# A change to a kernel

A Trainium2 kernel in raw Bass. Each change is traced through the code before it is run; then its result is given, and at the end why.

## The inputs

From the reference program:

~~~python
kernel_name = 'mk_seq_postln_d1_jaxref_r8_45ca34'
_drawn_inputs = setup_inputs
def setup_inputs(seed: int=0):
    np.random.seed(seed)
    _w = jnp.asarray
    def _L0_attn_setup():
        import jax, jax.numpy as jnp
        import numpy as np
        D_MODEL = 128
        NUM_HEADS = 16
        D_HEAD = D_MODEL // NUM_HEADS
        LAMBDA_INIT = 0.8
        EPS = 1e-05
        B, N = (4, 128)
        key = jax.random.key(seed)
        ks = jax.random.split(key, 10)
        w_scale = 1.0 / np.sqrt(D_MODEL)
        d2 = 2 * D_HEAD * NUM_HEADS
        return {'X': jax.random.normal(ks[0], (B, N, D_MODEL), jnp.float32), 'Wq': jax.random.normal(ks[1], (d2, D_MODEL), jnp.float32) * w_scale, 'Wk': jax.random.normal(ks[2], (d2, D_MODEL), jnp.float32) * w_scale, 'Wv': jax.random.normal(ks[3], (d2, D_MODEL), jnp.float32) * w_scale, 'Wo': jax.random.normal(ks[4], (D_MODEL, d2), jnp.float32) * w_scale, 'lq1': jax.random.normal(ks[5], (NUM_HEADS, D_HEAD), jnp.float32), 'lk1': jax.random.normal(ks[6], (NUM_HEADS, D_HEAD), jnp.float32), 'lq2': jax.random.normal(ks[7], (NUM_HEADS, D_HEAD), jnp.float32), 'lk2': jax.random.normal(ks[8], (NUM_HEADS, D_HEAD), jnp.float32), 'rms_scale': jnp.ones((2 * D_HEAD,), jnp.float32)}
    _L0_attn_in = _L0_attn_setup()
    def _L0_ffn_setup():
        import jax, jax.numpy as jnp
        import numpy as np
        key = jax.random.key(seed)
        k0, k1, k2, k3 = jax.random.split(key, 4)
        B, S, D, F, E = (8, 256, 128, 256, 8)
        x = jax.random.normal(k0, (B, S, D), dtype=jnp.float32)
        Wg = jax.random.normal(k1, (D, E), dtype=jnp.float32) * 0.02
        W1 = jax.random.normal(k2, (E, D, F), dtype=jnp.float32) * 0.02
        W2 = jax.random.normal(k3, (E, F, D), dtype=jnp.float32) * 0.02
        return {'x': x, 'Wg': Wg, 'W1': W1, 'W2': W2}
    _L0_ffn_in = _L0_ffn_setup()
    _d = {'L0_attn_X': _L0_attn_in['X'], 'L0_attn_Wq': _L0_attn_in['Wq'], 'L0_attn_Wk': _L0_attn_in['Wk'], 'L0_attn_Wv': _L0_attn_in['Wv'], 'L0_attn_Wo': _L0_attn_in['Wo'], 'L0_attn_lq1': _L0_attn_in['lq1'], 'L0_attn_lk1': _L0_attn_in['lk1'], 'L0_attn_lq2': _L0_attn_in['lq2'], 'L0_attn_lk2': _L0_attn_in['lk2'], 'L0_attn_rms_scale': _L0_attn_in['rms_scale'], 'L0_ffn_Wg': _L0_ffn_in['Wg'], 'L0_ffn_W1': _L0_ffn_in['W1'], 'L0_ffn_W2': _L0_ffn_in['W2']}
    _x0 = _d['L0_attn_X']
    _d['L0_attn_X'] = jax.random.normal(jax.random.fold_in(jax.random.key(seed), 1), (2, 1024, 128), dtype=_x0.dtype)
    del _x0
    return _d
def setup_inputs(seed=0):
    import zlib
    import numpy as np
    out = dict(_drawn_inputs(seed))
    spreads = {'L0_attn_rms_scale': (1.0, 0.2)}
    factors = {'L0_ffn_Wg': 8.0, 'L0_ffn_W1': 8.0, 'L0_ffn_W2': 8.0}
    for name, (base, spread) in spreads.items():
        noise = np.random.default_rng([zlib.crc32(name.encode()), seed]).standard_normal(out[name].shape)
        drawn = base * np.exp(spread * noise) if base else spread * noise
        out[name] = jnp.asarray(drawn.astype(out[name].dtype))
    for name, factor in factors.items():
        out[name] = (out[name] * factor).astype(out[name].dtype)
    return out
~~~

## The kernel

This version passes the check below. Parts that the changes do not touch are left out, as marked.

~~~python
from contextlib import ExitStack
import concourse.bass as bass
from concourse import mybir
ALU = mybir.AluOpType
ACT = mybir.ActivationFunctionType
AX = mybir.AxisListType
F32 = mybir.dt.float32
BF16 = mybir.dt.bfloat16
I32 = mybir.dt.int32
B, N, D = 2, 1024, 128
H, DH = 16, 8
E, F = 8, 256
T = B * N
CAP = T // E
LAMBDA_INIT, EPS = 0.8, 1e-5
SCALE = float(DH) ** -0.5
P = 128
BANK = 512
NT = N // P
TT = T // P
MAPS = 4
GB = 2 * H // MAPS
G = B * GB
ROWS = 9 * DH
SROWS = ROWS + 2
NBUF = 3
NRING = 4
NRING_B = 3
NSLOT = 6
COLS = 4
MAX_TILES = [7, 6, 4, 5, 0, 3, 1, 2]
FIRST_TILES = [3, 0, 1, 2, 7, 6, 4, 5]
SHIFT_LAG = 6
PIECE = 256
LEAD, LAG = 0.3, 0.26
FAR = 1 << 40
MAP_ORDER = (0, 2, 1, 3)
def taken(c0, c1):
    if c1 - c0 == MAPS:
        return slice(0, MAPS), [(c, c) for c in MAP_ORDER]
    if c1 - c0 == 2:
        return slice(c0 // 2, MAPS, 2), [(c0 // 2 + 2 * k, k) for k in range(2)]
    return slice(MAP_ORDER[c0], MAP_ORDER[c0] + 1), [(MAP_ORDER[c0], 0)]
def mirrored(c):
    return c // 2 == 1
def spans(lo, hi):
    out = []
    while lo < hi:
        end = min(hi, (lo // BANK + 1) * BANK)
        out.append((lo, end))
        lo = end
    return out
LOAD_INC = 6 * 16
N_SMALL = P // (2 * DH) + 9
N_QK = B * 2 * 2 * 2
N_FIRST_QK = 4
N_EARLY_QK = 5
N_PROJ = N_QK + TT
PROJ_BANKS = 4
PROJ_FIRST = 9
PROJ_EVERY = 2
PROJ_ORDER = list(range(PROJ_FIRST)) + [i + d for i in range(PROJ_FIRST, N_QK) for d in (0, N_QK - PROJ_FIRST)] + list(range(2 * N_QK - PROJ_FIRST, N_PROJ))
STORED = [range(N_FIRST_QK), range(N_FIRST_QK, 6), range(6, 11), range(11, N_QK)]
SLOT_STORES = {1: 1, 2: 2, 4: 3}
WARM = 9
N_BITS = 30
SEARCH = N_BITS // 2
QUADS = TT // 4
HALF_Q = QUADS // B
N_HID = E * 2 * QUADS
Y_SOON = 3
Y_BLOCKS = [(4 * q, 4 * q + 4) for q in range(QUADS - 1)] + [(TT - 4, TT - 1), (TT - 1, TT)]
Y_UNITS = [(j, e) for j in range(len(Y_BLOCKS)) for e in range(E)]
Y_BANKS = [3, 4, 0, 5, 6, 7]
def max_units(tiles):
    out = []
    for i in tiles:
        for n, (a, z) in enumerate(spans(0, P * (i + 1))):
            maps = max(1, 1 << (BANK // (z - a)).bit_length() - 1)
            out += [(i, n, c, c + min(maps, MAPS), a, z) for c in range(0, MAPS, min(maps, MAPS))]
    return out
def holds_diagonal(unit):
    return unit[-1] > P * unit[0]
TILES = [(0, s) for s in range(NT // 2)] + [(1, s) for s in range(NT)]
NTILE = len(TILES)
def tile_span(j):
    half, s = TILES[j]
    return max(P * s, BANK * half), BANK * (half + 1)
def masked(j):
    return tile_span(j)[0] == P * TILES[j][1]
def tile_of(unit):
    return TILES.index((unit[3] // BANK, unit[0]))
def score_units(j):
    a, z = tile_span(j)
    maps = min(MAPS, max(1, 1 << (BANK // (z - a)).bit_length() - 1))
    return [(TILES[j][1], c, c + maps, a, z) for c in range(0, MAPS, maps)]
def pieces(j):
    a, z = tile_span(j)
    step_by = PIECE if TILES[j][1] else BANK
    return [(lo, min(lo + step_by, z)) for lo in range(a, z, step_by)]
def width(unit):
    return (unit[-1] - unit[-2]) * (unit[-3] - unit[-4])
MAX_ITEMS = [max_units(MAX_TILES if g else FIRST_TILES) for g in range(G)]
N_SCORE = [len(score_units(j)) for j in range(NTILE)]
def plan():
# ... lines 106 to 109 left out
    for g in range(G):
        at = 0
        for unit in MAX_ITEMS[g]:
            streams["a"].append((g - 1 - LEAD + at / total, "max", g, unit))
            at += width(unit) + 62
    rows = [i for i, x in enumerate(streams["a"]) if x[3] == MAX_ITEMS[x[2]][-1]]
    for g in reversed(range(G)):
        at = min(rows[g] + 1 + (SHIFT_LAG if g else 1), len(streams["a"]))
# ... lines 118 to 120 left out
    for g in range(G):
        at = 0
        for j in range(NTILE):
            mine = score_units(j)
            for k, unit in enumerate(mine):
                streams["b"].append((g + (at + sizes[j] * k / len(mine)) / total, "score", g, unit))
            cut = pieces(j)
            for k, span in enumerate(cut):
                streams["p"].append((g + LAG + (at + sizes[j] * k / len(cut)) / total, "product", g, (j, span)))
            at += sizes[j]
# ... lines 131 to 141 left out
    def dense_step():
        nonlocal dve
        name, q = steps.pop(0)
        dve = max(dve, now + fill) + {"heads": 1300, "project": 2150, "x1": 650, "logits": 250}[name]
        dense_at[name, q] = dve + 100
        if (name, q) == ("project", HALF_Q - 1):
            dve += 2500
            for k in range(HALF_Q):
                dve += 1250
                dense_at["normal", k] = dve + 100
    def dense_ready():
        name, q = steps[0]
        if name == "heads":
            return dense_at.get(("heads", q - 1) if q else ("begin", 0), FAR)
        if name == "project":
            return max(dense_at["heads", q], dense_at["project", q - 1] if q else 0)
        return dense_at["normal" if name == "x1" else "x1", q]
# ... lines 159 to 173 left out
    def after_mask():
        nonlocal pool
        if stages and stages[0][0] <= pool:
            _, g, k = stages.pop(0)
            pool += (1060, 850, 735)[k]
            pool_order.append(("norm", g, k))
            if k < 2:
                stages.insert(0, (pool + 100, g, k + 1))
# ... lines 182 to 202 left out
    def flush_copies(start):
        nonlocal act
        while copies and copies[0][0] <= start:
            at, g, half = copies.pop(0)
            act = max(act, at) + 477
            act_order.append(("copy", g, half))
            copied[g, half] = act + 130
            if half:
                outs.extend([(act + 130 + wake, g, 0), (act + 130 + wake, g, 1)])
# ... lines 212 to 304 left out
PE_ORDER, DVE_ORDER, ACT_ORDER, POOL_ORDER = plan()
A_PLACE, A_LAST, B_THROUGH, B_OUT = {}, {}, {}, {}
# ... lines 307 to 329 left out
def build(nc, X, XT, WqT, WkT, WvT, WoT, lq1, lk1, lq2, lk2, rms, Wg, W1, W2, c_ident, c_causal, c_same, c_before,
          c_weight, c_step, c_causal2, c_ident2, c_keep, out):
    parts_dram = nc.dram_tensor("parts", (2, 3, G * MAPS * DH, N), BF16).ap()
    first_dram = nc.dram_tensor("first", (3, 2, 2, MAPS * DH, BANK), BF16).ap()
    ctx = ExitStack()
    with ctx:
        def sb(name, shape, dt=F32):
            return ctx.enter_context(nc.sbuf_tensor(name, shape, dt))
        def sem(name):
            return ctx.enter_context(nc.semaphore(name))
        x_tok = sb("x_tok", [P, TT, D])
        xT = sb("xT", [P, T])
# ... lines 342 to 352 left out
        before = sb("before", [P, P])
# ... lines 354 to 365 left out
        def operand(whole, first, g, rows, c, a, z):
            if g:
                return whole[g % NBUF][0:rows, c, a:z]
            at = (a // BANK * MAPS + c) * BANK
            return first[0:rows, at + a % BANK:at + a % BANK + z - a]
        p_at = NBUF * nq
        probs = [arena[:, p_at + k * nq // 2:p_at + (k + 1) * nq // 2].rearrange("p (c n) -> p c n", c=MAPS) for k in range(NSLOT)]
        group_sb = a_b[:, 2 * nq:2 * nq + 3 * BANK].rearrange("p (r n) -> p r n", r=3)
# ... lines 374 to 377 left out
        rest = sb("rest", [P, 2, BANK])
# ... lines 379 to 396 left out
        def m_part(r):
            return m_parts[:, r, :].rearrange("p (h z) -> p h z", z=3 * m_half)[:, :, 0:m_half]
# ... lines 399 to 435 left out
        bank = [ctx.enter_context(nc.psum_tensor(f"bank{i}", [P, BANK], F32)) for i in range(8)]
# ... lines 437 to 451 left out
        s_pool_const = sem("s_pool_const")
        s_proj = sem("s_proj")
        s_gproj = sem("s_gproj")
        s_hi = sem("s_hi")
        s_rest = sem("s_rest")
        s_mid = sem("s_mid")
        s_lo = sem("s_lo")
        s_block = sem("s_block")
        s_brest = sem("s_brest")
# ... lines 461 to 493 left out
        s_prob = sem("s_prob")
        s_prt = sem("s_prt")
        s_count = sem("s_count")
        s_total = sem("s_total")
        s_tie = sem("s_tie")
        s_tiesum = sem("s_tiesum")
        s_selt = sem("s_selt")
        s_sel = sem("s_sel")
        s_gate = sem("s_gate")
        s_hid = sem("s_hid")
        s_gelu = sem("s_gelu")
        s_y = sem("s_y")
        s_yacc = sem("s_yacc")
        s_var = sem("s_var")
        s_std = sem("s_std")
        s_final = sem("s_final")
        s_out = sem("s_out")
        block = ctx.enter_context(nc.Block())
        def proj_bank(i):
            return bank[NRING + PROJ_ORDER.index(i) % PROJ_BANKS]
        def heads_bank(q):
            return 3 if q == 3 else 0
        def project_bank(q):
            return 0 if q == 3 else 2
        def x1_bank(q):
            return q % HALF_Q + q // HALF_Q
        def logits_bank(q):
            return 2 + q // HALF_Q
        def first_q_rows(h, r):
            rows, at, width, part = slice(3 * r * DH, 3 * (r + 1) * DH), h * MAPS * BANK, MAPS * BANK, 4 * MAPS * DH * BANK
            src = bass.AP(first_dram.tensor, r * part + h * DH * width, [[width, DH], [0, 3], [1, width]])
            return first_q[rows, at:at + width], src
        def first_k_rows(h, r):
            rows, at, width, part = slice(3 * r * DH, 3 * (r + 1) * DH), h * MAPS * BANK, MAPS * BANK, 4 * MAPS * DH * BANK
            src = bass.AP(first_dram.tensor, (2 + h) * DH * width, [[width, DH], [part, 3], [1, width]])
            return first_k[rows, at:at + width], src
        @block.sync
        def _(sp):
            sp.dma_start(xT[:, 0:BANK], XT[:, 0:BANK]).then_inc(s_x, 16)
            sp.dma_start(wq[:, :], WqT).then_inc(s_x, 16)
            sp.dma_start(xT[:, BANK:N], XT[:, BANK:N]).then_inc(s_xrest, 16)
            sp.wait_ge(s_x, 16 * 2)
            sp.dma_start(xT[:, N:T], XT[:, N:T]).then_inc(s_x2, 16)
            sp.dma_start(wv[:, :], WvT).then_inc(s_x2, 16)
            sp.dma_start(causal[:, BANK - P:BANK], c_causal).then_inc(s_masks, 16)
            sp.dma_start(ident[:, :], c_ident).then_inc(s_masks, 16)
            def store_first(r):
                sp.dma_start(first_dram[r].rearrange("q h f n -> (q h f) n"), group_sb[:, r, :]).then_inc(s_first[r], 16)
            def store(u):
                b, half, t0, qk = u // 8, u // 4 % 2, u // 2 % 2 * BANK, u % 2
                p0 = MAPS * DH if u < N_FIRST_QK else 0
                f0 = (2 * b + half) * P
                sp.dma_start(parts_dram[qk, :, f0 + p0:f0 + P, t0:t0 + BANK].rearrange("r p n -> p r n"),
                             part_sb[u][p0:P, :, :]).then_inc(s_stored[[u in x for x in STORED].index(True)], 16)
            def load(g):
                buf, row, group, part = g % NBUF, MAPS * N, MAPS * DH * N, G * MAPS * DH * N
                for r in range(3):
                    rows = slice(3 * r * DH, 3 * (r + 1) * DH)
                    q_src = bass.AP(parts_dram.tensor, g * group + r * part, [[row, DH], [0, 3], [1, row]])
                    k_src = bass.AP(parts_dram.tensor, g * group + 3 * part, [[row, DH], [part, 3], [1, row]])
                    sp.dma_start(q_op[buf][rows, :, :].rearrange("p c n -> p (c n)"), q_src).then_inc(s_load[buf], 16)
                    sp.dma_start(k_op[buf][rows, :, :].rearrange("p c n -> p (c n)"), k_src).then_inc(s_load[buf], 16)
            def shift(g):
                sp.wait_ge(s_afree, A_PLACE["shift", g] + 1)
                for r in range(2):
                    sp.dma_start(a_b[ROWS + r:ROWS + r + 1, g % NBUF * nq:(g % NBUF + 1) * nq].rearrange("a (x q) -> a x q", q=P),
                                 mT[r * MAPS * NT:(r + 1) * MAPS * NT, :]).then_inc(s_shift, 16)
            for r, done in enumerate((s_hi, s_mid, s_lo)):
                sp.wait_ge(done, 1)
                store_first(r)
            sp.wait_ge(s_pool_const, 1)
            for r in range(2):
                sp.wait_ge(s_first[r], 16)
                sp.dma_start(*first_q_rows(0, r)).then_inc(s_half[0], 16)
            sp.wait_ge(s_first[2], 16)
            for r in range(3):
                sp.dma_start(*first_k_rows(0, r)).then_inc(s_half[0], 16)
            sp.dma_start(*first_q_rows(0, 2)).then_inc(s_half[0], 16)
            for r in range(3):
                sp.dma_start(*first_q_rows(1, r)).then_inc(s_half[1], 16)
                sp.dma_start(*first_k_rows(1, r)).then_inc(s_half[1], 16)
            sp.dma_start(identb2[:, :].bitcast(I32), c_ident2).then_inc(s_mirror, 16)
            sp.dma_start(keep, c_keep).then_inc(s_mirror, 16)
            for m, v in enumerate((lq1, lk1, lq2, lk2)):
                sp.dma_start(lvec[:, m, :, :].rearrange("p h d -> p (h d)"),
                             v.rearrange("(a h) d -> a (h d)", a=1).partition_broadcast(P)).then_inc(s_lam, 16)
            for u in range(N_EARLY_QK):
                sp.wait_ge(s_lo, u + 2)
                store(u)
            sp.wait_ge(s_stored[0], 16 * len(STORED[0]))
            load(1)
            for u in range(N_EARLY_QK, N_QK):
                sp.wait_ge(s_blo, u - N_EARLY_QK + 1)
                store(u)
            shift(0)
            load(2)
            for k in range(1, len(STORED)):
                sp.wait_ge(s_stored[k], 16 * len(STORED[k]))
            small = [(rmscol[2 * DH * r:2 * DH * (r + 1), :], rms.rearrange("(n a) -> n a", a=1)) for r in range(P // (2 * DH))]
            small += [(same[:, :], c_same), (before[:, :], c_before),
                      (wo[:, :, :], WoT.rearrange("(a p) n -> p a n", p=P)), (wg[:, :], Wg),
                      (w1[:, :, :], W1.rearrange("e p f -> p e f")),
                      (w2[:, :, :, :], W2.rearrange("e (a p) n -> p e a n", p=P)),
                      (x_tok[:, :, :], X.rearrange("b (t p) d -> p (b t) d", p=P)),
                      (weight[:, :, :], c_weight.unsqueeze(0).partition_broadcast(P)),
                      (change[:, :, :], c_step.unsqueeze(0).partition_broadcast(P))]
# ... lines 600 to 602 left out
            for g in range(2, G):
# ... lines 604 to 606 left out
                shift(g)
            for j, (t0, t1) in enumerate(Y_BLOCKS):
                sp.wait_ge(s_final, j + 1)
                b, n0 = t0 // NT, t0 % NT * P
# ... lines 611 to 614 left out
        def _(pool):
# ... lines 616 to 623 left out
            def block_low(k):
                pool.wait_ge(s_bmid, k + 1)
                nc.gpsimd.tensor_tensor(out=part_sb[N_EARLY_QK + k][:, 2, :], in0=block_sb[:, k % 6, :],
                                        in1=part_sb[N_EARLY_QK + k][:, 1, :], op=ALU.subtract).then_inc(s_blo, 1)
            for k in range(N_QK - N_EARLY_QK):
                pool.wait_ge(s_block, k + 1)
                nc.gpsimd.tensor_tensor(out=block_sb[:, k % 6, :], in0=block_sb[:, k % 6, :],
                                        in1=part_sb[N_EARLY_QK + k][:, 0, :], op=ALU.subtract).then_inc(s_brest, 1)
                if k >= 1:
                    block_low(k - 1)
            block_low(N_QK - N_EARLY_QK - 1)
            pool.wait_ge(s_vcopy, TT)
            nc.gpsimd.tensor_copy(v_grp[:, 0, :, :, 0:2 * DH], v_all[:, 0, :, :, :]).then_inc(s_vgrp, 1)
            def waited(s, value):
                pool.wait_ge(s, value)
                pool.sem_inc(s_seen, 1)
            def over_sums(g):
                if g:
                    waited(s_ochain, 3 * g)
                waited(s_rinv, g + 1)
                nc.gpsimd.tensor_tensor(out=o_norm[:, :, :, :].rearrange("p t c d -> p (t c) d"),
                                        in0=o_tr[:, :, :, 0:2 * DH].rearrange("p t c d -> p (t c) d"),
                                        in1=rinv[:, :, :].rearrange("p t c -> p (t c)").unsqueeze(2).broadcast_to([P, NT * MAPS, 2 * DH]),
                                        op=ALU.mult).then_inc(s_ochain, 1)
            def weigh_second(g):
                waited(s_ochain, 3 * g + 1)
                if g == 0:
                    waited(s_nlam, 4)
                pool.sem_inc(s_ouse, 1)
                lam = nlam[:, g, :]
                for h in range(2):
                    last = nc.gpsimd.tensor_tensor(out=o_two[:, :, h, :], in0=o_norm[:, :, 2 * h + 1, :],
                                                   in1=lam[:, h:h + 1].unsqueeze(1).broadcast_to([P, NT, 2 * DH]), op=ALU.mult)
                last.then_inc(s_ochain, 1)
            def add_maps(g):
                waited(s_ochain, 3 * g + 2)
                nc.gpsimd.tensor_tensor(out=o_all[:, 1 + g, :, :, :], in0=o_norm[:, :, 0:MAPS:2, :],
                                        in1=o_two[:, :, :, :], op=ALU.add).then_inc(s_ochain, 1)
            first_mask = True
            for kind, g, what in POOL_ORDER:
                if kind == "mask":
# ... lines 665 to 667 left out
                                            fill=0.0, base=0, pattern=[[0, 2], [1, P]], channel_multiplier=-1)
                    if first_mask:
                        pool.wait_ge(s_mirror, 32)
                        first_mask = False
                    nc.gpsimd.tensor_tensor(out=probs[slot][:, 2:4, 0:P].bitcast(I32), in0=probs[slot][:, 2:4, 0:P].bitcast(I32),
                                            in1=keep.unsqueeze(1).broadcast_to([P, 2, P]), op=ALU.mult).then_inc(s_mask, 1)
                elif kind == "values":
                    nc.gpsimd.tensor_copy(v_grp[:, g % NBUF, :, :, 0:2 * DH].rearrange("p h t d -> p (h t) d"),
                                          v_all[:, g, :, :, :].rearrange("p h t d -> p (h t) d")).then_inc(s_vgrp, 1)
                else:
                    (over_sums, weigh_second, add_maps)[what](g)
        @block.scalar
        def _(act):
            nc.scalar.dma_start(wk[:, :], WkT).then_inc(s_wk, 16)
            nc.scalar.dma_start(causal2[:, BANK - P:BANK], c_causal2).then_inc(s_causal2, 16)
            def early(k):
                return (group_sb, bank[1]) if k == 0 else (part_sb[k - 1], proj_bank(k - 1))
            def mid(k):
                act.wait_ge(s_rest, k + 1)
                nc.scalar.activation(early(k)[0][:, 1, :], rest[:, k % 2, :], ACT.Copy).then_inc(s_mid, 1)
            for k in range(1 + N_EARLY_QK):
                if k:
                    act.wait_ge(s_proj, k)
                else:
                    act.wait_ge(s_gproj, 1)
                nc.scalar.activation(early(k)[0][:, 0, :], early(k)[1][:, :], ACT.Copy).then_inc(s_hi, 1)
                if k >= 1:
                    mid(k - 1)
            mid(N_EARLY_QK)
            def block_mid(k):
                act.wait_ge(s_brest, k + 1)
                nc.scalar.activation(part_sb[N_EARLY_QK + k][:, 1, :], block_sb[:, k % 6, :], ACT.Copy).then_inc(s_bmid, 1)
            def copy_values(t):
                act.wait_ge(s_vproj, t + 1)
                b, i = t // NT, t % NT
                nc.scalar.activation(v_all[:, b * GB:(b + 1) * GB, :, i, :],
                                     proj_bank(N_QK + t)[:, 0:2 * DH * H].rearrange("p (h g d) -> p g h d", g=GB, h=2),
                                     ACT.Copy).then_inc(s_vcopy, 1)
            for u in range(N_EARLY_QK, N_QK):
                k = u - N_EARLY_QK
                act.wait_ge(s_proj, u + 1)
                if k >= 6:
                    act.wait_ge(s_blo, k - 5)
                nc.scalar.activation(block_sb[:, k % 6, :], proj_bank(u)[:, :], ACT.Copy)
                nc.scalar.activation(part_sb[u][:, 0, :], proj_bank(u)[:, :], ACT.Copy).then_inc(s_block, 1)
                if u >= PROJ_FIRST:
                    copy_values(u - PROJ_FIRST)
                if k >= 1:
                    block_mid(k - 1)
            block_mid(N_QK - N_EARLY_QK - 1)
            for t in range(N_QK - PROJ_FIRST, TT):
                copy_values(t)
            act.wait_ge(s_stored[0], 16 * len(STORED[0]))
            def copy_out(g, half):
                act.wait_ge(s_pfree, NSLOT + g * NTILE + (NTILE if half else NT // 2))
                nc.scalar.activation(oT[:, half * BANK:(half + 1) * BANK], pv[:, :], ACT.Copy).then_inc(s_ocopy, 1)
            def out_transposed(g, half, idx):
                if half == 0 and g:
                    act.wait_ge(s_ouse, g)
                act.wait_ge(s_bfill, COLS * (idx + 1))
                nc.scalar.activation(o_tr[:, 4 * half:4 * half + 4, :, :].rearrange("p t c d -> p (t c d)"), ring_b[idx % NRING_B][:, :],
                                     ACT.Copy).then_inc(s_bfree, 1)
            def score(g, unit, idx):
                s, c0, c1, a, z = unit
# ... lines 732 to 754 left out
            def exponentials(b):
                act.wait_ge(s_lgsub, b + 1)
                nc.scalar.activation(key[:, b * NT:(b + 1) * NT, :], pr[:, b * NT:(b + 1) * NT, :], ACT.Exp).then_inc(s_lgexp, 1)
            exponentials(0)
            for kind, i in late_order():
# ... lines 760 to 768 left out
                elif kind == "heads":
                    act.wait_ge(s_oct, i + 1)
                    nc.scalar.activation(ocT[1][:, i % HALF_Q, 0:2, :, :].rearrange("p t a n -> p (t a n)"), bank[heads_bank(i)][:, :], ACT.Copy)
                    nc.scalar.activation(ocT[1][:, i % HALF_Q, 2:4, :, :].rearrange("p t a n -> p (t a n)"), bank[heads_bank(i) + 1][:, :],
                                         ACT.Copy).then_inc(s_octc, 1)
                elif kind == "x1":
                    act.wait_ge(s_x1t, i + 1)
                    nc.scalar.activation(xT[:, i * BANK:(i + 1) * BANK], bank[x1_bank(i)][:, :], ACT.Copy).then_inc(s_x1tc, 1)
                elif kind == "exp":
                    exponentials(i)
            for j, (t0, t1) in enumerate(Y_BLOCKS):
                act.wait_ge(s_var, j + 1)
                nc.scalar.activation(rstd[:, t0:t1], rstd[:, t0:t1], ACT.Sqrt).then_inc(s_std, 1)
        @block.vector
        def _(dve):
            nc.vector.memset(ones[:, :], 1.0).then_inc(s_warm, 1)
            nc.vector.memset(causal[:, 0:BANK - P], 0.0)
            nc.vector.memset(causal2[:, 0:BANK - P], 0.0).then_inc(s_const, 1)
            nc.vector.memset(m_parts[:, :, :], 0.0)
            nc.vector.memset(m_raw[:, :, :, :, :], -3.0e38).then_inc(s_const, 1)
            def early(k):
                return (group_sb, bank[1]) if k == 0 else (part_sb[k - 1], proj_bank(k - 1))
            def low(k):
                dve.wait_ge(s_mid, k + 1)
                nc.vector.tensor_tensor(out=early(k)[0][:, 2, :], in0=rest[:, k % 2, :], in1=early(k)[0][:, 1, :],
                                        op=ALU.subtract).then_inc(s_lo, 1)
            for k in range(1 + N_EARLY_QK):
                dve.wait_ge(s_hi, k + 1)
                if k >= 2:
                    dve.wait_ge(s_lo, k - 1)
                nc.vector.tensor_tensor(out=rest[:, k % 2, :], in0=early(k)[1][:, :], in1=early(k)[0][:, 0, :],
                                        op=ALU.subtract).then_inc(s_rest, 1)
                if k >= 1:
                    low(k - 1)
            low(N_EARLY_QK)
            dve.wait_ge(s_masks, 16 * 2)
            nc.vector.tensor_copy(identb[:, :], ident[:, :]).then_inc(s_const, 1)
            def weigh_vectors():
                dve.wait_ge(s_lam, 16 * 4)
                nc.vector.tensor_tensor(out=lprod[:, :, :, :], in0=lvec[:, 0:4:2, :, :], in1=lvec[:, 1:4:2, :, :], op=ALU.mult).then_inc(s_nlam, 1)
                dve.wait_ge(s_nlam, 1)
                nc.vector.tensor_reduce(out=lsum[:, :, :], in_=lprod[:, :, :, :], axis=AX.X, op=ALU.add).then_inc(s_nlam, 1)
            def weigh_maps():
                dve.wait_ge(s_lexp, 1)
                for b in range(B):
                    nc.vector.scalar_tensor_tensor(out=nlam[:, b * GB:(b + 1) * GB, :].rearrange("p g h -> p (g h)"),
                                                   in0=lexp[:, 1, :], scalar=-LAMBDA_INIT, in1=lexp[:, 0, :],
                                                   op0=ALU.add, op1=ALU.subtract).then_inc(s_nlam, 1)
            dve.wait_ge(s_const, 3)
            dve.wait_ge(s_causal2, 16)
            def take_max(g, unit, slot):
# ... lines 820 to 823 left out
                if holds_diagonal(unit):
                    for c, k in places:
                        here = slice(k * w, (k + 1) * w)
                        last = nc.vector.tensor_tensor_reduce(out=summed[:, slot, here], in0=src[:, here],
                                                              in1=(causal2 if mirrored(c) else causal)[:, BANK - w:BANK], scale=1.0,
                                                              scalar=-3.0e38, op0=ALU.add, op1=ALU.max, accum_out=to[:, c:c + 1])
                    return last
                return nc.vector.tensor_reduce(out=to[:, these], in_=src[:, 0:(c1 - c0) * w].rearrange("p (c k) -> p c k", k=w),
                                               axis=AX.X, op=ALU.max)
            def split_max(g, k):
                if k == 0:
                    dve.wait_ge(s_afree, A_LAST[g] + 1)
                    dve.wait_ge(s_mchain, 3 * g)
                    nc.vector.tensor_reduce(out=m_neg[:, :], in_=m_raw[:, g % 2, :, :, :].rearrange("p c t n -> p (c t) n"),
                                            axis=AX.X, op=ALU.max, negate=True).then_inc(s_mchain, 1)
                elif k == 1:
                    dve.wait_ge(s_mchain, 3 * g + 1)
                    nc.vector.tensor_copy(m_part(0), m_neg[:, :].rearrange("p (h z) -> p h z", h=2)).then_inc(s_mchain, 1)
                else:
                    dve.wait_ge(s_mchain, 3 * g + 2)
                    nc.vector.tensor_tensor(out=m_part(1), in0=m_neg[:, :].rearrange("p (h z) -> p h z", h=2), in1=m_part(0),
                                            op=ALU.subtract).then_inc(s_mchain, 1)
            def copy_shift(g, idx):
                if g:
                    dve.wait_ge(s_shift, 32 * g)
                nc.vector.tensor_copy(mT[:, :], ring_a[idx % NRING][0:2 * MAPS * NT, 0:P]).then_inc(s_afree, 1)
            def invert_sums(g):
                dve.wait_ge(s_bfree, B_OUT[g])
                nc.vector.reciprocal(rinv[:, :, :], o_tr[:, :, :, 2 * DH]).then_inc(s_rinv, 1)
            idx = 0
            for kind, g, what in DVE_ORDER:
# ... lines 855 to 872 left out
            def link(ins):
                chain[0] += 1
                ins.then_inc(s_dchain, 1)
                dve.wait_ge(s_dchain, chain[0])
            V = nc.vector
            def invert_root(x, n):
                g, s = guess[:, 0:n], step[:, 0:n]
                link(V.tensor_scalar(g.bitcast(I32), x.bitcast(I32), 1, None, ALU.logical_shift_right))
                link(V.tensor_scalar(g.bitcast(I32), g.bitcast(I32), -1.0, float(0x5F3759DF), ALU.mult, ALU.add))
                for k in range(3):
                    link(V.scalar_tensor_tensor(out=s, in0=g, scalar=-0.5, in1=g, op0=ALU.mult, op1=ALU.mult))
                    link(V.tensor_tensor(out=s, in0=s, in1=x, op=ALU.mult))
                    link(V.scalar_tensor_tensor(out=x if k == 2 else g, in0=s, scalar=1.5, in1=g, op0=ALU.add, op1=ALU.mult))
            def squares(g0, g1):
                b = g0 // GB
                n = (g1 - g0) * NT * 2
                at = sq_at[b] + (g0 - b * GB) * NT * 2 * 2 * DH
                sq = arena[:, at:at + n * 2 * DH].rearrange("p (n d) -> p n d", d=2 * DH)
                flat = o_all[:, 1 + g0:1 + g1, :, :, :].rearrange("p g t h d -> p (g t h) d")
                link(V.tensor_tensor(out=sq, in0=flat, in1=flat, op=ALU.mult))
                link(V.tensor_reduce(out=ss[:, g0 * NT * 2:g1 * NT * 2], in_=sq, axis=AX.X, op=ALU.add))
            def normalise_heads(b):
                n = GB * NT * 2
                ssb = ss[:, b * n:(b + 1) * n]
                link(V.tensor_scalar(ssb, ssb, 1.0 / (2 * DH), EPS, ALU.mult, ALU.add))
                invert_root(ssb, n)
                inv = ssb.rearrange("p (g t h) -> p g t h", g=GB, t=NT)
                for h in range(2):
                    last = V.tensor_tensor(out=o_tok[b][:, :, :, h, :].rearrange("p t g d -> p g t d"),
                                           in0=o_all[:, 1 + b * GB:1 + (b + 1) * GB, :, h, :],
                                           in1=inv[:, :, :, h].unsqueeze(3).broadcast_to([P, GB, NT, 2 * DH]), op=ALU.mult)
                last.then_inc(s_onorm, 1)
            def quad_stats(x, t0, t1):
                for t in range(t0, t1):
                    last = V.bn_stats(stats[:, t, :], x[:, t, :])
                link(last)
                for t in range(t0, t1):
                    last = V.bn_aggr(mv[:, t, :], stats[:, t, :])
                link(last)
                return V.tensor_scalar(rstd[:, t0:t1], mv[:, t0:t1, 1], EPS, None, ALU.add)
            def quad_normalised(x, t0, t1):
                for t in range(t0, t1):
                    last = V.tensor_scalar(x[:, t, :], x[:, t, :], mv[:, t, 0:1], rstd[:, t:t + 1], ALU.subtract, ALU.mult)
                return last
            def residual(q):
                dve.wait_ge(s_proj_o, q + 1)
                xq = x_tok[:, 4 * q:4 * q + 4, :].rearrange("p t d -> p (t d)")
                V.tensor_tensor(out=xq, in0=bank[project_bank(q)][:, :], in1=xq, op=ALU.add).then_inc(s_x1sum, 1)
                dve.wait_ge(s_x1sum, q + 1)
                link(quad_stats(x_tok, 4 * q, 4 * q + 4))
            def first_layernorm(b):
                invert_root(rstd[:, b * NT:(b + 1) * NT], NT)
                for q in range(b * HALF_Q, (b + 1) * HALF_Q):
                    quad_normalised(x_tok, 4 * q, 4 * q + 4).then_inc(s_x1, 1)
            def router_logits(b):
                tiles = slice(b * NT, (b + 1) * NT)
                dve.wait_ge(s_logit, (b + 1) * HALF_Q)
                at = b * NT * E
                link(V.tensor_copy(lg[:, tiles, :], bank[logits_bank(b * HALF_Q)][:, at:at + NT * E].rearrange("p (t e) -> p t e", e=E)))
                link(V.tensor_reduce(out=rt1[:, tiles], in_=lg[:, tiles, :], axis=AX.X, op=ALU.max))
                V.tensor_tensor(out=pr[:, tiles, :], in0=lg[:, tiles, :], in1=rt1[:, tiles].unsqueeze(2).broadcast_to([P, NT, E]),
                                op=ALU.subtract).then_inc(s_lgsub, 1)
            dve.wait_ge(s_w, 16 * N_SMALL)
            link(V.tensor_scalar(wo[:, :, :], wo[:, :, :], rmscol[:, 0:1], 1.0 - LAMBDA_INIT, ALU.mult, ALU.mult))
# ... lines 937 to 949 left out
            for q in range(HALF_Q):
                dve.wait_ge(s_x1t, q + 1)
                V.tensor_copy(xT[:, q * BANK:(q + 1) * BANK], bank[x1_bank(q)][:, :]).then_inc(s_x1tc, 1)
            router_logits(0)
            V.tensor_copy(sameb[:, :], same[:, :])
# ... lines 955 to 966 left out
            def wide(x):
                return x.unsqueeze(2).broadcast_to([P, TT, E])
# ... lines 969 to 993 left out
            link(V.tensor_scalar(need[:, :], bank[1][:, 8:9], -1.0, float(CAP), ALU.mult, ALU.add))
            link(V.tensor_tensor(out=need[:, :], in0=need[:, :], in1=bank[1][:, 16:17], op=ALU.subtract))
            link(V.scalar_tensor_tensor(out=cmp2[:, :], in0=scan[:, :], scalar=need[:, 0:1], in1=cmp2[:, :],
                                        op0=ALU.is_le, op1=ALU.mult))
# ... lines 998 to 1014 left out
            dve.wait_ge(s_gate, 1)
            for j, (t0, t1) in enumerate(Y_BLOCKS):
                for e in range(E):
                    i = Y_UNITS.index((j, e))
                    dve.wait_ge(s_y, i + 1)
                    if e >= 1:
                        dve.wait_ge(s_yacc, i)
                    for t in range(t0, t1):
                        last = V.scalar_tensor_tensor(out=y[:, t, :], in0=bank[Y_BANKS[i % len(Y_BANKS)]][:, (t - t0) * D:(t - t0 + 1) * D],
                                                      scalar=gate[:, t, e:e + 1], in1=(y if e else x_tok)[:, t, :],
                                                      op0=ALU.mult, op1=ALU.add)
                    last.then_inc(s_yacc, 1)
                dve.wait_ge(s_yacc, (j + 1) * E)
                quad_stats(y, t0, t1).then_inc(s_var, 1)
                dve.wait_ge(s_std, j + 1)
                link(V.reciprocal(rstd[:, t0:t1], rstd[:, t0:t1]))
                quad_normalised(y, t0, t1).then_inc(s_final, 1)
        @block.tensor
        def _(pe):
            def projection(i):
                place = PROJ_ORDER.index(i)
                dst, last = proj_bank(i), PROJ_ORDER[place - PROJ_BANKS] if place >= PROJ_BANKS else -1
                if 0 <= last < N_EARLY_QK:
                    pe.wait_ge(s_rest, last + 2)
                elif N_EARLY_QK <= last < N_QK:
                    pe.wait_ge(s_block, last - N_EARLY_QK + 1)
                elif last >= N_QK:
                    pe.wait_ge(s_vcopy, last - N_QK + 1)
                if i < N_QK:
                    b, half, w, t0 = i // 8, i // 4 % 2, (wq, wk)[i % 2], i // 2 % 2 * BANK
                    nc.tensor.matmul(dst[:, :], w[:, half * P:(half + 1) * P],
                                     xT[:, b * N + t0:b * N + t0 + BANK], start=True, stop=True).then_inc(s_proj, 1)
                else:
                    t = i - N_QK
                    heads_of = wv[:, :].rearrange("p (g h d) -> p g h d", g=GB, h=2)
                    for h in range(2):
                        for j in range(COLS):
                            b = t * P + 32 * (COLS - 1 - j if h else j)
                            at = dst[32 * j:32 * (j + 1), h * DH * H:(h + 1) * DH * H].rearrange("p (g d) -> p g d", g=GB)
                            last = nc.tensor.matmul(at, xT[:, b:b + 32], heads_of[:, :, h, :], start=True, stop=True)
                    last.then_inc(s_vproj, 1)
            pe.wait_ge(s_warm, 1)
            for i in range(WARM):
                nc.tensor.matmul(bank[0][:, 0:P], ones[:, :], ones[:, :], start=True, stop=True)
            def keep_busy(cols, dst=bank[0], at=0):
                nc.tensor.matmul(dst[:, at:at + cols], wq[:, 0:P], xT[:, 0:cols], start=True, stop=True)
            def keep_shape():
                for j in range(COLS):
                    nc.tensor.matmul(pv[32 * j:32 * (j + 1), :], identb[:, 32 * j:32 * (j + 1)],
                                     identb[:, :].unsqueeze(1).broadcast_to([P, BANK // P, P]), start=True, stop=True)
            pe.wait_ge(s_x, 16 * 2)
            for j, w in enumerate((wq, wk)):
                if w is wk:
                    pe.wait_ge(s_wk, 16)
                for h in range(2):
                    if (w, h) == (wq, 1):
                        pe.wait_ge(s_xrest, 16)
                    last = nc.tensor.matmul(bank[1][64 * j + 32 * h:64 * j + 32 * (h + 1), :], w[:, 0:MAPS * DH],
                                            xT[:, h * BANK:(h + 1) * BANK], start=True, stop=True)
            last.then_inc(s_gproj, 1)
            for i in range(PROJ_BANKS):
                projection(i)
            for i in range(PROJ_BANKS, PROJ_FIRST - 1):
                keep_busy(PIECE, bank[2 + i // 2 % 2], i % 2 * PIECE)
                projection(i)
            pe.wait_ge(s_x2, 16 * 2)
            keep_busy(PIECE)
            projection(PROJ_FIRST - 1)
            keep_busy(BANK)
            lanes = [0] * COLS
            sums_in = [[[False] * BANK for j in range(COLS)] for k in range(NRING_B)]
            def in_turn(columns):
                at = 0
                for j in sorted(range(COLS), key=lambda j: (lanes[j], columns[j])):
                    at = max(at, lanes[j])
                    lanes[j] = at + columns[j]
                    yield j
            def max_unit(g, unit, idx):
                i, n, c0, c1, a, z = unit
                if idx >= NRING:
                    pe.wait_ge(s_afree, idx - NRING + 1)
                places = taken(c0, c1)[1]
                for c, k in places:
                    rows = [COLS - 1 - j if mirrored(c) else j for j in range(COLS)]
                    cols = [z - a - (P - 32 * (b + 1) if holds_diagonal(unit) else 0) for b in rows]
                    for j in in_turn(cols):
                        q0, at = i * P + 32 * rows[j], k * (z - a)
                        last = nc.tensor.matmul(ring_a[idx % NRING][32 * j:32 * (j + 1), at:at + cols[j]],
                                                operand(q_op, first_q, g, ROWS, c, q0, q0 + 32),
                                                operand(k_op, first_k, g, ROWS, c, a, a + cols[j]), start=True, stop=True)
                        if (c, k) == places[-1]:
                            last.then_inc(s_afill, 1)
            def shift_unit(g, idx):
                pe.wait_ge(s_mchain, 3 * (g + 1))
                pe.wait_ge(s_afree, idx - NRING + 1)
                if g == 0:
                    pe.wait_ge(s_mirror, 32)
                for h, unit_matrix in enumerate((identb, identb2)):
                    for r in range(2):
                        last = nc.tensor.matmul(ring_a[idx % NRING][MAPS * NT * r:MAPS * NT * (r + 1), 0:P],
                                                m_parts[:, r, MAPS * NT * h:MAPS * NT * (h + 1)], unit_matrix[:, :],
                                                start=h == 0, stop=h == 1)
                        last.then_inc(s_afill, 1)
            def score_unit(g, unit, idx):
# ... lines 1119 to 1122 left out
                for c, k in places:
# ... lines 1124 to 1127 left out
                    for j in in_turn([z - a - x for x in skip]):
                        k0 = s * P + 32 * rows[j]
                        sums_in[idx % NRING_B][j][at + skip[j]:at + z - a] = [False] * (z - a - skip[j])
                        last = nc.tensor.matmul(ring_b[idx % NRING_B][32 * j:32 * (j + 1), at + skip[j]:at + z - a],
                                                operand(k_op, first_k, g, SROWS, c, k0, k0 + 32),
                                                operand(q_op, first_q, g, SROWS, c, a + skip[j], z), start=True, stop=True)
                        if (c, k) == places[-1]:
                            last.then_inc(s_bfill, 1)
            def out_unit(g, half, idx):
                pe.wait_ge(s_ocopy, 2 * g + half + 1)
                pe.wait_ge(s_bfree, idx - NRING_B + 1)
                for t in range(4):
                    last = nc.tensor.transpose(ring_b[idx % NRING_B][:, t * P:(t + 1) * P],
                                               oT[:, half * BANK + t * P:half * BANK + (t + 1) * P], ident[:, :])
                    last.then_inc(s_bfill, 1)
                lanes[:] = [0] * COLS
                sums_in[idx % NRING_B] = [[True] * BANK for j in range(COLS)]
            def products(g, j, span):
                a, z = span
# ... lines 1147 to 1155 left out
                for c in in_turn([4 * (z - a)] * COLS):
                    last = nc.tensor.matmul(pv[32 * c:32 * c + 32, a - half * BANK:z - half * BANK],
                                            v_grp[:, g % NBUF, c // 2, s, :],
                                            probs[tile % NSLOT][:, c, a - base:z - base],
# ... lines 1160 to 1162 left out
            def heads(q):
                pe.wait_ge(s_onorm, q // HALF_Q + 1)
                if 1 <= q < HALF_Q:
                    pe.wait_ge(s_octc, q)
                for t in range(4):
                    for a in range(2):
                        last = nc.tensor.transpose(bank[heads_bank(q) + t // 2][:, (t % 2 * 2 + a) * P:(t % 2 * 2 + a + 1) * P],
                                                   o_tok[q // HALF_Q][:, 4 * (q % HALF_Q) + t, 4 * a:4 * a + 4, :, :].rearrange("p g h d -> p (g h d)"),
                                                   ident[:, :])
                last.then_inc(s_oct, 1)
            def project(q):
                pe.wait_ge(s_octc, q + 1)
                if q:
                    pe.wait_ge(s_x1sum, q)
                for t in range(4):
                    for a in range(2):
                        last = nc.tensor.matmul(bank[project_bank(q)][:, t * D:(t + 1) * D], ocT[q // HALF_Q][:, q % HALF_Q, t, a, :],
                                                wo[:, a, :], start=a == 0, stop=a == 1)
                last.then_inc(s_proj_o, 1)
            def x1_transposed(q):
                pe.wait_ge(s_x1, q + 1)
                for t in range(4):
                    last = nc.tensor.transpose(bank[x1_bank(q)][:, t * P:(t + 1) * P], x_tok[:, 4 * q + t, :], ident[:, :])
                last.then_inc(s_x1t, 1)
            def logits(q):
                pe.wait_ge(s_x1tc, q + 1)
                for t in range(4 * q, 4 * q + 4):
                    last = nc.tensor.matmul(bank[logits_bank(q)][:, t * E:(t + 1) * E], xT[:, t * P:(t + 1) * P], wg[:, :],
                                            start=True, stop=True)
                last.then_inc(s_logit, 1)
# ... lines 1193 to 1229 left out
            def hidden(i):
                b, e, f, q = i // (2 * HALF_Q * E), i // (2 * HALF_Q) % E, i // HALF_Q % 2, i % HALF_Q
                if i >= 3:
                    pe.wait_ge(s_gelu, i - 2)
                n0 = (b * HALF_Q + q) * BANK
                nc.tensor.matmul(bank[5 + i % 3][:, :], w1[:, e, f * P:(f + 1) * P], xT[:, n0:n0 + BANK],
                                 start=True, stop=True).then_inc(s_hid, 1)
            def expert_out(i):
                j, e = Y_UNITS[i]
# ... lines 1239 to 1252 left out
            for kind, i in late_order():
# ... lines 1254 to 1257 left out
                elif kind == "probs":
                    pe.wait_ge(s_prob, 1)
                    nc.tensor.transpose(bank[0][:, 0:P], pr[:, :, :].rearrange("p t e -> p (t e)"), ident[:, :]).then_inc(s_prt, 1)
                elif kind == "search":
                    pe.wait_ge(s_count, i + 1)
                    nc.tensor.matmul(bank[1][:, 0:3], sameb[:, :], cnt[:, 0:3], start=True, stop=True).then_inc(s_total, 1)
                elif kind == "ties":
                    pe.wait_ge(s_tie, 1)
                    nc.tensor.matmul(bank[1][:, 8:9], sameb[:, :], cnt[:, 0:1], start=True, stop=True)
                    nc.tensor.matmul(bank[1][:, 16:17], beforeb[:, :], cnt[:, 1:2], start=True, stop=True).then_inc(s_tiesum, 1)
                elif kind == "y":
                    expert_out(i)
                elif kind == "picked":
                    pe.wait_ge(s_selt, 1)
                    nc.tensor.transpose(bank[2][:, 0:P], selT[:, :], ident[:, :]).then_inc(s_sel, 1)
            for i in range(Y_SOON, len(Y_UNITS)):
                expert_out(i)
_INS = ["X", "XT", "WqT", "WkT", "WvT", "WoT", "lq1", "lk1", "lq2", "lk2", "rms", "Wg", "W1", "W2",
        "c_ident", "c_causal", "c_same", "c_before", "c_weight", "c_step",
        "c_causal2", "c_ident2", "c_keep"]
def kernel(**inputs):
# ... lines 1279 to 1310 left out
    args = [nc.dram_tensor(n, a.shape, mybir.dt.from_np(a.dtype), kind="ExternalInput").ap() for n, a in ins.items()]
    args.append(nc.dram_tensor("out", (B, N, D), F32, kind="ExternalOutput").ap())
# ... lines 1313 to 1315 left out
~~~

## The check

Each version is built for the chip and then run in the instruction-level simulator with its race detector on. The run must end, and the outputs must be finite and agree with the reference within bounds. A version can fail by a data race, a semaphore race, a deadlock, NaN or inf, wrong values, a read of memory that it has not written, or a refusal by the build. The simulator fills memory that was never written with NaN and refuses most reads of bytes that still belong to an earlier tile.

## Change 1, to the kernel above

~~~diff
--- before.py
+++ after.py
@@ -63,6 +63,7 @@
 STORED = [range(N_FIRST_QK), range(N_FIRST_QK, 6), range(6, 11), range(11, N_QK)]
 SLOT_STORES = {1: 1, 2: 2, 4: 3}
 WARM = 9
+HALVES = (slice(0, PIECE), slice(PIECE, BANK))
 N_BITS = 30
 SEARCH = N_BITS // 2
 QUADS = TT // 4
@@ -559,7 +560,7 @@
                     sp.dma_start(a_b[ROWS + r:ROWS + r + 1, g % NBUF * nq:(g % NBUF + 1) * nq].rearrange("a (x q) -> a x q", q=P),
                                  mT[r * MAPS * NT:(r + 1) * MAPS * NT, :]).then_inc(s_shift, 16)
             for r, done in enumerate((s_hi, s_mid, s_lo)):
-                sp.wait_ge(done, 1)
+                sp.wait_ge(done, 2)
                 store_first(r)
             sp.wait_ge(s_pool_const, 1)
             for r in range(2):
@@ -578,7 +579,7 @@
                 sp.dma_start(lvec[:, m, :, :].rearrange("p h d -> p (h d)"),
                              v.rearrange("(a h) d -> a (h d)", a=1).partition_broadcast(P)).then_inc(s_lam, 16)
             for u in range(N_EARLY_QK):
-                sp.wait_ge(s_lo, u + 2)
+                sp.wait_ge(s_lo, u + 3)
                 store(u)
             sp.wait_ge(s_stored[0], 16 * len(STORED[0]))
             load(1)
@@ -683,15 +684,18 @@
             def early(k):
                 return (group_sb, bank[1]) if k == 0 else (part_sb[k - 1], proj_bank(k - 1))
             def mid(k):
+                act.wait_ge(s_rest, k + 2)
+                nc.scalar.activation(early(k)[0][:, 1, :], rest[:, k % 2, :], ACT.Copy).then_inc(s_mid, 1)
+            act.wait_ge(s_gproj, 1)
+            for c in HALVES:
+                nc.scalar.activation(group_sb[:, 0, c], bank[1][:, c], ACT.Copy).then_inc(s_hi, 1)
+            for k, c in enumerate(HALVES):
                 act.wait_ge(s_rest, k + 1)
-                nc.scalar.activation(early(k)[0][:, 1, :], rest[:, k % 2, :], ACT.Copy).then_inc(s_mid, 1)
-            for k in range(1 + N_EARLY_QK):
-                if k:
-                    act.wait_ge(s_proj, k)
-                else:
-                    act.wait_ge(s_gproj, 1)
+                nc.scalar.activation(group_sb[:, 1, c], rest[:, 0, c], ACT.Copy).then_inc(s_mid, 1)
+            for k in range(1, 1 + N_EARLY_QK):
+                act.wait_ge(s_proj, k)
                 nc.scalar.activation(early(k)[0][:, 0, :], early(k)[1][:, :], ACT.Copy).then_inc(s_hi, 1)
-                if k >= 1:
+                if k >= 2:
                     mid(k - 1)
             mid(N_EARLY_QK)
             def block_mid(k):
@@ -789,16 +793,22 @@
             def early(k):
                 return (group_sb, bank[1]) if k == 0 else (part_sb[k - 1], proj_bank(k - 1))
             def low(k):
-                dve.wait_ge(s_mid, k + 1)
+                dve.wait_ge(s_mid, k + 2)
                 nc.vector.tensor_tensor(out=early(k)[0][:, 2, :], in0=rest[:, k % 2, :], in1=early(k)[0][:, 1, :],
                                         op=ALU.subtract).then_inc(s_lo, 1)
-            for k in range(1 + N_EARLY_QK):
+            for k, c in enumerate(HALVES):
                 dve.wait_ge(s_hi, k + 1)
+                nc.vector.tensor_tensor(out=rest[:, 0, c], in0=bank[1][:, c], in1=group_sb[:, 0, c], op=ALU.subtract).then_inc(s_rest, 1)
+            for k, c in enumerate(HALVES):
+                dve.wait_ge(s_mid, k + 1)
+                nc.vector.tensor_tensor(out=group_sb[:, 2, c], in0=rest[:, 0, c], in1=group_sb[:, 1, c], op=ALU.subtract).then_inc(s_lo, 1)
+            for k in range(1, 1 + N_EARLY_QK):
+                dve.wait_ge(s_hi, k + 2)
                 if k >= 2:
-                    dve.wait_ge(s_lo, k - 1)
+                    dve.wait_ge(s_lo, k)
                 nc.vector.tensor_tensor(out=rest[:, k % 2, :], in0=early(k)[1][:, :], in1=early(k)[0][:, 0, :],
                                         op=ALU.subtract).then_inc(s_rest, 1)
-                if k >= 1:
+                if k >= 2:
                     low(k - 1)
             low(N_EARLY_QK)
             dve.wait_ge(s_masks, 16 * 2)
@@ -1035,7 +1045,7 @@
                 place = PROJ_ORDER.index(i)
                 dst, last = proj_bank(i), PROJ_ORDER[place - PROJ_BANKS] if place >= PROJ_BANKS else -1
                 if 0 <= last < N_EARLY_QK:
-                    pe.wait_ge(s_rest, last + 2)
+                    pe.wait_ge(s_rest, last + 3)
                 elif N_EARLY_QK <= last < N_QK:
                     pe.wait_ge(s_block, last - N_EARLY_QK + 1)
                 elif last >= N_QK:
~~~

### Trace

1. Hunks in order.
   - `HALVES`: column slices 0:256 and 256:512.
   - SP: the `store_first` waits on `s_hi`, `s_mid`, `s_lo` go from 1 to 2.
   - SP: `store(u)` waits on `s_lo` at `u + 3` instead of `u + 2`.
   - ACT: the k=0 high copy of `bank[1]` becomes two half copies, each incrementing `s_hi`. The k=0 mid copy becomes two halves incrementing `s_mid`. `mid(k)` waits `s_rest >= k + 2`. The loop starts at 1, and its inner `mid` starts at k=2.
   - DVE: two rest halves reading `bank[1]`, two low halves, then a loop from 1 with waits raised by one.
   - PE: `projection` waits `s_rest >= last + 3`.

2. Counts produced. k=0 gives 2 increments on each of `s_hi`, `s_rest`, `s_mid`, `s_lo`. Each k from 1 to 5 gives one, so item k ends at k+2 and every total is 7. `mid(k)` at `s_rest >= k+2` and `low(k)` at `s_mid >= k+2` both match. The rest instruction waits `s_hi >= k+2`: 3 for k=1, 7 for k=5. These agree.

3. SP. `store_first(0)` waits `s_hi >= 2`, which both half copies supply, so `group_sb[:, 0, :]` is whole. The same holds for `s_mid` and `s_lo`. `store(u)` stores `part_sb[u]`, which is `early(u+1)`, and its low part raises `s_lo` to u+3. For u=0 this is 3; for u=4 it is 7, the total. The high and mid parts precede the low one through the chain `s_hi`, `s_rest`, `s_mid`.

4. Reuse of `rest`. Could k=2 overwrite `rest[:, 0, :]` while a half is still read? ACT reads it in the two mid halves, and DVE has waited `s_mid >= 2`. DVE reads it in the two low halves, and k=2 waits `s_lo >= 2`. k=3 writes `rest[:, 1, :]` after `s_lo >= 3`, which is `low(1)`; that itself followed `s_mid >= 3`. k=5 waits `s_lo >= 5`, which is `low(3)`. k=1 writes the other buffer for the first time and needs no wait. No hazard on `rest`.

5. Read-after-write on the halves. DVE low half 0 reads `rest[:, 0, 0:256]`, its own output, after `s_mid >= 1`. ACT raised that only after `s_rest >= 1`, so the engine's own write had completed. Half 1 goes through `s_rest >= 2` and `s_mid >= 2`. The mid bytes of `group_sb[:, 1, c]` come from the same ACT increments. Ordered.

6. Deadlock. ACT after the high halves waits `s_rest` 1 and 2; DVE supplies both after `s_hi` 1 and 2, before any wait on `s_mid`. ACT k=1 needs `s_proj >= 1`, and PE issues `projection(0)` to `projection(3)` without a wait. `projection(4)` has last=0 and needs `s_rest >= 3`, given by DVE k=1 after ACT's `s_hi` 3 from projection 0. `projection(8)` has last=4 and needs 7, the rest of k=5. That asks for `s_lo >= 5`, hence `mid(3)`, which ACT issues after high copy 4 and before waiting for projection 5. No cycle.

7. PE reuse. `early(u+1)` reads `proj_bank(u)`, and its rest subtraction raises `s_rest` to u+3. `last + 3` therefore matches that reader, with the ACT high copy before it. For the middle case last=2, the wait is 5, produced by k=3. As for `bank[1]` itself, `projection` uses banks from `NRING` = 4 on, and the warm-up writes go to banks 0, 2 and 3. First-group operands depend on the third `store_first`, which follows `s_lo >= 2`, after every reader of `bank[1]`. The omitted `ready` does not change that chain of data.

8. Access to `bank[1]` in time. ACT issues
   `nc.scalar.activation(group_sb[:, 0, c], bank[1][:, c], ACT.Copy).then_inc(s_hi, 1)`
   twice with no wait between. DVE issues, after `dve.wait_ge(s_hi, 1)`,
   `nc.vector.tensor_tensor(out=rest[:, 0, c], in0=bank[1][:, c], in1=group_sb[:, 0, c], ...)`.
   With k=0, DVE reads columns 0:256 of bank 1, partitions 0 to 127. What orders this against ACT's second copy, which reads columns 256:512 of the same bank and the same partitions?
   - ACT's second copy waits for nothing from DVE; its next wait, `s_rest >= 1`, stands behind it.
   - DVE's first subtraction waits only for `s_hi >= 1`, the completion of ACT's first copy. It would need 2 to follow the second.
   Each copy covers 256 elements per lane, about 213 ns of streaming at 1.2 GHz. The second is already queued when the first completes, so the overlap is the ordinary schedule. The columns are disjoint, yet both instructions touch bank 1 in all four quadrants.

9. Does a read beside a read matter? The Trainium skill's PSUM page says two engines on one bank and quadrant at once raise `PSUM_COLLISION`, reads against reads included and disjoint columns included, with wrong data for colliding readers. Guarding is by bank and quadrant, not by address. Before the change, the one ACT copy of `bank[1]` completed before `s_hi` reached 1, so DVE never shared the bank. The split removes that ordering. The second DVE half waits `s_hi >= 2` and is clean; only the first pairs with ACT.

10. Similar overlaps in the loop. ACT high copy k+1 reads `proj_bank(k)` while DVE subtracts from `proj_bank(k-1)`. The projection banks rotate over four, so neighbours differ. Only `bank[1]` is shared.

11. Legality. Each DVE half has one PSUM input and one SBUF input, and ACT copies from PSUM are allowed. Slices start at multiples of 256 elements, so alignment holds. The values would be the same split as before if the reads did not collide.

12. Weighing. Counts, buffer reuse and progress all close. The remaining fault is the unordered ACT and DVE access to PSUM bank 1 during the first group's split, met near the kernel's start. The forecast is a PSUM bank conflict. The doubt is whether the check reports two reads of disjoint columns.

Verdict before the run: it fails with a data race (chance of passing: 36 in 100).

### Result

The version failed with a data race.

~~~text
PsumBankConflict: PSUM bank conflict (core 0): DVE READ(bank1) and the earlier Activation READ(bank1) both use PSUM bank 1, partitions 0-31, and nothing orders them: the earlier instruction is Activation instruction #4 and engine DVE is only synchronized with Activation instructions through #3.
Prior Instruction I-1107 : ACT Activation out=[dt.bfloat16@arena_set+8448:[[65536, 128], [1, 256]]] in=[dt.float32@bank1_set+256:[[512, 128], [1, 256]], 0, 1, 0] func=ActivationFunctionType.Copy  update:S[s_hi]++1
Current Instruction I-2949 : DVE TensorTensor wait:S[s_hi]>=1 out=[dt.float32@rest_set:[[1024, 128], [1, 256]]] in=[dt.float32@bank1_set:[[512, 128], [1, 256]], dt.bfloat16@arena_set+8192:[[65536, 128], [1, 256]]] op=AluOpType.subtract  update:S[s_rest]++1
Prior Instruction Traceback:
  File
~~~

## Trying a fix

Step 8 found this fault: I-1107, Activation instruction #4, reads `bank1_set+256`, while I-2949 waits only for `s_hi` 1 and so follows Activation through #3. Its wait must count both halves' increments. The traceback is cut.

~~~diff
--- before.py
+++ after.py
@@ -798,5 +798,5 @@
                                         op=ALU.subtract).then_inc(s_lo, 1)
             for k, c in enumerate(HALVES):
-                dve.wait_ge(s_hi, k + 1)
+                dve.wait_ge(s_hi, len(HALVES))
                 nc.vector.tensor_tensor(out=rest[:, 0, c], in0=bank[1][:, c], in1=group_sb[:, 0, c], op=ALU.subtract).then_inc(s_rest, 1)
             for k, c in enumerate(HALVES):
~~~

Both ACT copies of `bank[1]` complete before either DVE subtraction starts, and the ACT mid halves read only `rest`, so no shared bank remains. ACT raises `s_hi` to 2 before its first wait on `s_rest`, so no cycle arises. All totals stay at 7, and the halves still chain separately through `s_rest`, `s_mid` and `s_lo`. The remaining risk is a left-out line that waits on one of these changed counts. Chance of passing: 91 in 100.

The patched version passed the check.

The run confirms that waiting for both halves' `s_hi` increments closes the conflict, and the check reports no second fault behind it; the patched version was not run on a chip. The patch cures the fault. It gives up the overlap of the second high copy with the first subtraction; the mid and low steps still go by halves. Holding ACT's second copy until `s_rest` is 1 would also order the pair, untested.

## Why change 1 failed

The Trainium skill's PSUM page gives the rule: two engines must not be in one bank and 32-partition quadrant together, even when both read and the columns are disjoint. Before change 1, one whole copy preceded the only increment that DVE needed, so that order protected the bank.

The fault is real on a chip wherever the two reads overlap in time: the page measures status 1004 and mostly wrong data for colliding readers. This kernel on a chip: not run.

The trace in hindsight. The forecast was right. Steps 8 and 9 decided it, and both hold. Recounted: each of the four semaphores ends at 2 + 5 = 7; `store(4)` waits for 7; `projection(8)` has last=4 and waits for `s_rest` at 7; 256 elements at 1.2 GHz take about 213 ns. The result settles the doubt in step 12: the checker does report two reads of disjoint columns. Step 7's conclusion on the later use of `bank[1]` rests partly on left-out lines: SP's loads of the first operands raise `s_half` after `s_lo` reaches 2, but neither the wait of PE on `s_half` nor the definition of `ring_a` is printed. The pass of the patched version bears out steps 2 to 6 on counts, reuse and progress.

To carry over. When one PSUM-to-SBUF copy is split into pieces so that a second engine can start after the first piece, check whether the later pieces still read the same bank and quadrants. Disjoint columns and read-only access do not make that overlap safe; separate banks, separate quadrants or a wait that keeps the two accesses apart do. A wait for the last piece is one such wait.
